# A change to a kernel

A Trainium2 kernel in raw Bass. Each change is traced through the code before it is run; then its result is given, and at the end why.

## The inputs

From the reference program:

~~~python
kernel_name = 'mk_gnn_ffn_d4_gnn_r16_d9afd5'
~~~

The reference program's inputs, by name, type and shape:

~~~text
x: float32 [625, 512]
src: int32 [20000]
dst: int32 [20000]
edge_type_32: int32 [20000]
edge_weight: float32 [20000]
edge_weight1: float32 [20000, 1]
L0_gnn_weight: float32 [8, 512, 512]
L0_gnn_bias: float32 [512]
L0_ffn_Wg: float32 [512, 16]
L0_ffn_bg: float32 [16]
L0_ffn_We: float32 [16, 512, 512]
L0_ffn_be: float32 [16, 512]
L1_gnn_W_conv: float32 [512, 128]
L1_gnn_b_conv: float32 [128]
L1_gnn_W_lin: float32 [128, 512]
L1_gnn_b_lin: float32 [512]
L1_ffn_gate_weight: float32 [1, 512, 8]
L1_ffn_experts: float32 [8, 512, 512]
L2_gnn_bases: float32 [8, 512, 512]
L2_gnn_w_comp: float32 [32, 8]
L2_gnn_h_bias: float32 [512]
L2_ffn_W_ih: float32 [4, 2048, 512]
L2_ffn_W_hh: float32 [4, 2048, 512]
L2_ffn_b_ih: float32 [4, 2048]
L2_ffn_b_hh: float32 [4, 2048]
L2_ffn_W_sel: float32 [4, 1536]
L2_ffn_b_sel: float32 [4]
L3_gnn_W1: float32 [512, 1024]
L3_gnn_att_src1: float32 [4, 256]
L3_gnn_att_dst1: float32 [4, 256]
L3_gnn_b1: float32 [1024]
L3_gnn_W2: float32 [1024, 1024]
L3_gnn_att_src2: float32 [4, 256]
L3_gnn_att_dst2: float32 [4, 256]
L3_gnn_b2: float32 [1024]
L3_gnn_fcW: float32 [1024, 512]
L3_gnn_fcb: float32 [512]
L3_ffn_r_w1: float32 [512, 128]
L3_ffn_r_b1: float32 [128]
L3_ffn_r_w2: float32 [128, 3]
L3_ffn_r_b2: float32 [3]
L3_ffn_wq0: float32 [512, 512]
L3_ffn_wk0: float32 [512, 512]
L3_ffn_wv0: float32 [512, 512]
L3_ffn_wo0: float32 [512, 512]
L3_ffn_wq1: float32 [512, 512]
L3_ffn_wk1: float32 [512, 256]
L3_ffn_wv1: float32 [512, 256]
L3_ffn_wo1: float32 [512, 512]
L3_ffn_wq2: float32 [512, 512]
L3_ffn_wk2: float32 [512, 64]
L3_ffn_wv2: float32 [512, 64]
L3_ffn_wo2: float32 [512, 512]
~~~

## The kernel

This version passes the check below. Parts that the changes do not touch are left out, as marked.

~~~python
from contextlib import ExitStack
import concourse.bass as bass
from concourse import mybir
from concourse.alu_op_type import AluOpType as ALU
F32 = mybir.dt.float32
F16 = mybir.dt.float16
BF16 = mybir.dt.bfloat16
U32 = mybir.dt.uint32
I32 = mybir.dt.int32
ACT = mybir.ActivationFunctionType
X_AXIS = mybir.AxisListType.X
RMAX = bass.bass_isa.ReduceOp.absmax
N = 625
D = 512
R = 125
NT = N // R
KC = D // 128
# ... lines 18 to 24 left out
def allocate(nc, ctx, I):
    B = Buffers()
    B.I = I
    def sb(name, shape, dt):
        return ctx.enter_context(nc.sbuf_tensor(name, shape, dt))
    def sem(name):
        return ctx.enter_context(nc.semaphore(name))
    B.x = sb("x", [R, NT, D], F32)
    B.xn_full = sb("xn", [128, NT * D], F32)
    B.xn = B.xn_full[0:R, :].rearrange("p (j d) -> p j d", j=NT)
    B.xnT = sb("xnT", [128, KC * N], F32)
    B.ident = sb("ident", [128, 128], F32)
    B.iota_h = sb("iota_h", [R, N], F16)
    B.iota_f = sb("iota_f", [R, N], F32)
    B.ones = sb("ones", [128, 128], F32)
    B.zero = sb("zero", [128, 512], BF16)
    B.srci = sb("srci", [R, ET], I32)
    B.w = sb("w", [R, ET], F32)
    B.srcf = sb("srcf", [R, ET], F32)
    B.dstf = sb("dstf", [R, ET], F32)
    B.cnt = sb("cnt", [R, NT, N], F32)
    B.wdeg = sb("wdeg", [R, NT], F32)
    B.stats = sb("ln_stats_sb", [R, NT, 6], F32)
    B.mv = sb("ln_mv", [R, NT, 2], F32)
    B.var = sb("ln_var_sb", [R, NT], F32)
    B.root = sb("ln_root", [R, NT], F32)
    B.rstd = sb("ln_rstd_sb", [R, NT], F32)
    B.bank = [ctx.enter_context(nc.psum_tensor(f"bank{i}", [128, 512], F32)) for i in range(8)]
    B.ln_stats, B.ln_aggr, B.ln_rstd, B.ln_norm, B.ln_turn, B.ln_xnT, B.ln_var, B.ln_sqrt = [
        sem(n) for n in ("ln_stats", "ln_aggr", "ln_rstd", "ln_norm", "ln_turn", "ln_xnT", "ln_var", "ln_sqrt")]
    B.ln_calls = 0
    return B
def load_constants(nc, B):
    I = B.I
    with ExitStack() as ctx:
        loaded = ctx.enter_context(nc.semaphore("const_loaded"))
        block = ctx.enter_context(nc.Block())
        @block.sync
        def _(sp):
            sp.dma_start(B.x[:], I["x"].rearrange("(j p) d -> p j d", p=R)).then_inc(loaded, 16)
            sp.dma_start(B.ident[:], I["c_ident"]).then_inc(loaded, 16)
            sp.wait_ge(loaded, 32)
        @block.vector
        def _(dve):
            nc.vector.memset(B.ones[:], 1.0)
            nc.vector.memset(B.zero[:], 0.0)
        @block.gpsimd
        def _(pool):
            nc.gpsimd.iota(B.iota_f[:], [[1, N]], base=0, channel_multiplier=0,
                           allow_small_or_imprecise_dtypes=True)
            nc.gpsimd.iota(B.iota_h[:], [[1, N]], base=0, channel_multiplier=0,
                           allow_small_or_imprecise_dtypes=True)
# ... lines 77 to 107 left out
        def _(pe):
            for j in range(NT):
                pe.wait_ge(B.ln_norm, base + j + 1)
                for c in range(KC):
                    t = nc.tensor.transpose(B.bank[j][:, c * R:(c + 1) * R],
                                            B.xn[:, j, c * 128:(c + 1) * 128], B.ident[0:R, 0:R])
                t.then_inc(B.ln_turn, 1)
        @block.scalar
        def _(act):
            act.wait_ge(B.ln_var, call + 1)
            nc.scalar.activation(B.root[:], B.var[:], ACT.Sqrt).then_inc(B.ln_sqrt, 1)
            for j in range(NT):
                act.wait_ge(B.ln_turn, base + j + 1)
                nc.scalar.copy(B.xnT[:].rearrange("p (c n) -> p c n", c=KC)[:, :, j * R:(j + 1) * R],
                               B.bank[j][:, 0:KC * R].rearrange("p (c n) -> p c n", c=KC)).then_inc(B.ln_xnT, 1)
def count_edges(nc, ctx, B):
    I = B.I
    def sb(name, shape, dt):
        return here.enter_context(nc.sbuf_tensor(name, shape, dt))
    def sem(name):
        return nc.alloc_semaphore(name)
    (loaded, cast, wsplit, hot_ready, hot_used, wcols, done) = [
        sem("cnt_" + n) for n in "loaded cast wsplit hot_ready hot_used wcols done".split()]
    evac = sem("cnt_evac")
    S = N + 3
    TAIL = S - 512
    with ExitStack() as here:
# ... lines 135 to 139 left out
        block = here.enter_context(nc.Block())
# ... lines 141 to 143 left out
        def _(sp):
            for dst, name in ((B.srci, "src"), (dsti, "dst"), (B.w, "edge_weight")):
                sp.dma_start(dst[:], I[name].rearrange("(p k) -> p k", p=R)).then_inc(loaded, 16)
        @block.vector
        def _(dve):
# ... lines 149 to 174 left out
            for m in range(NT):
                nc.vector.tensor_copy(B.cnt[:, m, 0:512], B.bank[m][0:R, :]).then_inc(evac, 1)
                nc.vector.tensor_copy(B.cnt[:, m, 512:N], tail(m)[:, 0:N - 512]).then_inc(evac, 1)
                nc.vector.tensor_reduce(B.wdeg[:, m:m + 1], tail(m)[:, N - 512:TAIL], X_AXIS, ALU.add).then_inc(evac, 1)
# ... lines 179 to 195 left out
def chebyshev(nc, ctx, B):
    I = B.I
    K = I["L0_gnn_weight"].shape[0]
    def sb(name, shape, dt):
        return here.enter_context(nc.sbuf_tensor(name, shape, dt))
    def sem(name):
        return nc.alloc_semaphore(name)
    (w_loaded0, w_loaded1, bias_loaded, deg_done, dinv_step, row_done, lap_step, xw_done, prod_done, b_ready,
     half_ready, w_used, fin, root_done, rsqrt_step) = [sem("cheb_" + n) for n in (
         "w_loaded0 w_loaded1 bias_loaded deg_done dinv_step row_done lap_step xw_done prod_done b_ready "
         "half_ready w_used fin root_done rsqrt_step").split()]
    w_loaded = (w_loaded0, w_loaded1)
    xnT = B.xnT[:].rearrange("p (c n) -> p c n", c=KC)
    with ExitStack() as here:
# ... lines 210 to 219 left out
        block = here.enter_context(nc.Block())
        @block.sync
        def _(sp):
            sp.dma_start(bias[:], I["L0_gnn_bias"].rearrange("(a d) -> a d", a=1)).then_inc(bias_loaded, 16)
            for i, k in enumerate(reversed(range(K))):
                if i >= 2:
                    sp.wait_ge(w_used, i - 1)
                sp.dma_start(wk[:, i % 2], I["L0_gnn_weight"][k].rearrange("(c p) n -> p c n", p=128)
                             ).then_inc(w_loaded[i % 2], 16)
# ... lines 229 to 276 left out
        def _(act):
            act.wait_ge(dinv_step, 3)
            nc.scalar.activation(root[:], deg[:], ACT.Sqrt).then_inc(root_done, 1)
        @block.tensor
        def _(pe):
# ... lines 282 to 293 left out
            for i, k in enumerate(reversed(range(K))):
                pe.wait_ge(w_loaded[i % 2], 16 * (i // 2 + 1))
# ... lines 296 to 322 left out
def route_expert(nc, ctx, B):
    I = B.I
    EX = I["L0_ffn_Wg"].shape[1]
    def sb(name, shape, dt):
        return here.enter_context(nc.sbuf_tensor(name, shape, dt))
    def sem(name):
        return nc.alloc_semaphore(name)
    (g_loaded, e_loaded, mean_ready, logit_done, top_step, exp_done, picked, gate_ready, gate_wide, gate_kept,
     prod_done) = [sem("route_" + n) for n in (
         "g_loaded e_loaded mean_ready logit_done top_step exp_done picked gate_ready gate_wide gate_kept "
         "prod_done").split()]
    xnT = B.xnT[:].rearrange("p (c n) -> p c n", c=KC)
    with ExitStack() as here:
# ... lines 336 to 338 left out
        be = sb("route_be", [1, D], F32)
# ... lines 340 to 351 left out
        block = here.enter_context(nc.Block())
        @block.sync
        def _(sp):
            sp.dma_start(wg[:], I["L0_ffn_Wg"].rearrange("(c p) e -> p c e", p=128)).then_inc(g_loaded, 16)
            sp.dma_start(bg[:], I["L0_ffn_bg"].rearrange("(a e) -> a e", a=1)).then_inc(g_loaded, 16)
            sp.wait_ge(picked, 1)
            e = sp.value_load(pick[0:1, 0:1], min_val=0, max_val=EX - 1)
            sp.dma_start(we[:], I["L0_ffn_We"].rearrange("e (c p) n -> p (e c) n", p=128)[:, bass.ds(e * KC, KC), :]
                         ).then_inc(e_loaded, 16)
            sp.dma_start(be[:], I["L0_ffn_be"][bass.ds(e, 1), :]).then_inc(e_loaded, 16)
        @block.vector
        def _(dve):
            nc.vector.tensor_reduce(total[:], xnT, X_AXIS, ALU.add).then_inc(top_step, 1)
# ... lines 365 to 386 left out
        def _(act):
            act.wait_ge(top_step, 4)
            nc.scalar.activation(score[:], logit[:], ACT.Exp, bias=neg_top[:], accum_out=total_e[:]
                                 ).then_inc(exp_done, 1)
        @block.tensor
        def _(pe):
# ... lines 393 to 403 left out
            for m in range(NT):
                o = B.bank[m][0:R, :]
                nc.tensor.matmul(o, B.ones[0:1, 0:R], be[:], start=True, stop=False)
                for c in range(KC):
                    last = nc.tensor.matmul(o, xnT[:, c, m * R:(m + 1) * R], we[:, c, :], start=False,
# ... lines 409 to 413 left out
def gcn(nc, ctx, B):
    I = B.I
    H = I["L1_gnn_W_conv"].shape[1]
    def sb(name, shape, dt):
        return here.enter_context(nc.sbuf_tensor(name, shape, dt))
    def sem(name):
        return nc.alloc_semaphore(name)
    (loaded, deg_step, root_done, rsqrt_step, h_done, h_scaled, h_stored, idx_kept, hot_ready,
     hot_used, agg_done, agg_kept, bias_ready, bias_done, out_done) = [sem("gcn_" + n) for n in (
         "loaded deg_step root_done rsqrt_step h_done h_scaled h_stored idx_kept hot_ready "
         "hot_used agg_done agg_kept bias_ready bias_done out_done").split()]
    gathered = [sem(f"gcn_gathered{i}") for i in range(SLOTS)]
    idx_ready = [sem(f"gcn_idx_ready{i}") for i in range(SLOTS // LOT)]
    h_dram = nc.dram_tensor("gcn_h_rows", (N, H), F32, kind="Internal").ap()
    xnT = B.xnT[:].rearrange("p (c n) -> p c n", c=KC)
    with ExitStack() as here:
        wc = sb("gcn_wc", [128, KC, H], F32)
        wl = sb("gcn_wl", [H, D], F32)
        bc = sb("gcn_bc", [H, 1], F32)
        bl = sb("gcn_bl", [1, D], F32)
# ... lines 434 to 444 left out
        block = here.enter_context(nc.Block())
        @block.sync
        def _(sp):
            sp.dma_start(wc[:], I["L1_gnn_W_conv"].rearrange("(c p) h -> p c h", p=128)).then_inc(loaded, 16)
            sp.dma_start(wl[:], I["L1_gnn_W_lin"]).then_inc(loaded, 16)
            sp.dma_start(bc[:], I["L1_gnn_b_conv"].rearrange("(h a) -> h a", a=1)).then_inc(loaded, 16)
            sp.dma_start(bl[:], I["L1_gnn_b_lin"].rearrange("(a d) -> a d", a=1)).then_inc(loaded, 16)
            sp.wait_ge(h_scaled, NT)
            sp.dma_start(h_dram.rearrange("(j p) h -> p j h", p=R), h[:]).then_inc(h_stored, 16)
        @block.gpsimd
        def _(pool):
            pool.wait_ge(h_stored, 16)
            with pool.Fori(1, ET // SLOTS + 1) as g:
                for i in range(SLOTS):
                    if i % LOT == 0:
                        pool.wait_ge(h_stored, 16)
# ... lines 461 to 466 left out
        def _(dve):
# ... lines 468 to 477 left out
            for m in range(NT):
                dve.wait_ge(h_done, m + 1)
# ... lines 480 to 511 left out
        def _(act):
            act.wait_ge(deg_step, 3)
            nc.scalar.activation(root[:], deg[:], ACT.Sqrt).then_inc(root_done, 1)
        @block.tensor
        def _(pe):
            pe.wait_ge(loaded, 64)
            for m in range(NT):
                for c in range(KC):
                    last = nc.tensor.matmul(B.bank[2 + m][0:R, 0:H], xnT[:, c, m * R:(m + 1) * R], wc[:, c, :],
                                            start=(c == 0), stop=(c == KC - 1))
                last.then_inc(h_done, 1)
# ... lines 523 to 549 left out
def choose_experts(nc, ctx, B):
    I = B.I
# ... lines 552 to 554 left out
    def sb(name, shape, dt):
        return here.enter_context(nc.sbuf_tensor(name, shape, dt))
    def sem(name):
        return nc.alloc_semaphore(name)
    (g_loaded, w_loaded0, w_loaded1, logit_done, step, sum_done, gates_ready, gatesT_done, pick_step, taken_ready,
     taken_done, prod_done, added) = [sem("choose_" + n) for n in (
         "g_loaded w_loaded0 w_loaded1 logit_done step sum_done gates_ready gatesT_done pick_step taken_ready "
         "taken_done prod_done added").split()]
    w_loaded = (w_loaded0, w_loaded1)
    xnT = B.xnT[:].rearrange("p (c n) -> p c n", c=KC)
    with ExitStack() as here:
        wg = sb("choose_wg", [128, KC, EX], F32)
        we = sb("choose_we", [128, 2, KC, D], F32)
# ... lines 568 to 579 left out
        block = here.enter_context(nc.Block())
        def over_n(ap):
            return ap.rearrange("p (a e) -> p a e", a=1).to_broadcast((R, NT, EX))
        def over_e(ap):
            return ap.rearrange("p (j a) -> p j a", a=1).to_broadcast((R, NT, EX))
        @block.sync
        def _(sp):
            sp.dma_start(wg[:], I["L1_ffn_gate_weight"].rearrange("a (c p) e -> p (a c) e", p=128)
                         ).then_inc(g_loaded, 16)
            for e in range(EX):
                if e >= 2:
                    sp.wait_ge(prod_done, NT * (e - 1))
                sp.dma_start(we[:, e % 2], I["L1_ffn_experts"][e].rearrange("(c p) n -> p c n", p=128)
                             ).then_inc(w_loaded[e % 2], 16)
        @block.vector
        def _(dve):
# ... lines 596 to 599 left out
            for it in range(SINKHORN_ITERS):
                dve.wait_ge(sum_done, it + 1)
                nc.vector.tensor_reduce(by_e[:], B.bank[6][0:R, 0:NT * EX].rearrange("p (j e) -> p e j", j=NT),
                                        X_AXIS, ALU.add).then_inc(step, 1)
# ... lines 604 to 608 left out
                nc.vector.tensor_reduce(by_n[:], gates[:], X_AXIS, ALU.add).then_inc(step, 1)
# ... lines 610 to 632 left out
            nc.vector.tensor_reduce(last_e[:], order[:], X_AXIS, ALU.max).then_inc(pick_step, 1)
# ... lines 634 to 650 left out
        def _(pe):
            pe.wait_ge(g_loaded, 16)
            for m in range(NT):
                for c in range(KC):
                    last = nc.tensor.matmul(B.bank[5][0:R, m * EX:(m + 1) * EX], xnT[:, c, m * R:(m + 1) * R],
# ... lines 656 to 660 left out
                                 gates[:].rearrange("p j e -> p (j e)"), start=True, stop=True
                                 ).then_inc(sum_done, 1)
            pe.wait_ge(gates_ready, SINKHORN_ITERS + 1)
            for m in range(NT):
                o = B.bank[0][0:EX, m * R:(m + 1) * R] if m < 4 else B.bank[1][0:EX, 0:R]
                last = nc.tensor.transpose(o, gates[:, m, :], B.ident[0:R, 0:R])
            last.then_inc(gatesT_done, 1)
            pe.wait_ge(taken_ready, 1)
            for m in range(NT):
                last = nc.tensor.transpose(B.bank[2][0:R, m * EX:(m + 1) * EX], taken[:, m * R:(m + 1) * R],
                                           B.ident[0:EX, 0:EX])
            last.then_inc(taken_done, 1)
            for e in range(EX):
                pe.wait_ge(w_loaded[e % 2], 16 * (e // 2 + 1))
                for m in range(NT):
                    i = e * NT + m
                    if i >= 8:
                        pe.wait_ge(added, i - 7)
                    elif i == 0:
                        pe.wait_ge(pick_step, 4 + 2 * ROUNDS)
                    for c in range(KC):
                        last = nc.tensor.matmul(B.bank[i % 8][0:R, :], xnT[:, c, m * R:(m + 1) * R],
                                                we[:, e % 2, c, :], start=(c == 0), stop=(c == KC - 1))
                    last.then_inc(prod_done, 1)
GROUP = 16
L2_BASES = 8
def relational(nc, ctx, B):
    with nc.sbuf_tensor("rel_largest", [128, L2_BASES + 2], F32) as largest:
# ... lines 689 to 694 stand in the diff
    NR = I["c_w_compT"].shape[1]
# ... lines 696 to 720 stand in the diff
        mix = sb("rel_mix", [128, GROUP, NR], F32)
        ho = sb("rel_h_sb", [128, 3, Q, D], F32)
# ... lines 723 to 836 stand in the diff
    NR = I["c_w_compT"].shape[1]
    NB = L2_BASES
    def sb(name, shape, dt):
        return here.enter_context(nc.sbuf_tensor(name, shape, dt))
    def sem(name):
        return nc.alloc_semaphore(name)
    (loaded, idx_step, max_step, max_all, scale_step, norm_ready, hi_ready, lo_ready, hot_ready, used, bias_done,
     done) = [sem("sum_" + n) for n in (
         "loaded idx_step max_step max_all scale_step norm_ready hi_ready lo_ready hot_ready used bias_done "
         "done").split()]
    gathered = [sem(f"sum_gathered{i}") for i in range(SLOTS)]
    idx_ready = [sem(f"sum_idx_ready{i}") for i in range(SLOTS // LOT)]
    with ExitStack() as here:
        et = sb("sum_et", [R, ET], I32)
        norm = sb("sum_norm", [R, ET], F32)
        bias = sb("sum_bias", [1, D], F32)
        idxf = sb("sum_idxf", [R, ET], F32)
        idx_all = sb("sum_idx_all", [R, ET + AHEAD * LOT], I32)
        idx = sb("sum_idx", [R, SLOTS], I32)
        rows = sb("sum_rows", [R, SLOTS, D], F32)
        parts = sb("sum_parts", [R, BUFS, 2, D], F16)
        hot = sb("sum_hot", [R, BUFS, N], F16)
        mx = sb("sum_mx", [128, 3], F32)
        mxa = sb("sum_mxa", [128, 3], F32)
        bound = sb("sum_bound", [128, 1], F32)
        expo = sb("sum_expo", [128, 1], I32)
        code = sb("sum_code", [128, 2], I32)
        bits = sb("sum_bits", [128, 2], I32)
        scale, inv = bits[0:R, 0:1].bitcast(F32), bits[0:R, 1:2].bitcast(F32)
        block = here.enter_context(nc.Block())
        @block.sync
        def _(sp):
            sp.dma_start(et[:], I["edge_type_32"].rearrange("(p k) -> p k", p=R)).then_inc(loaded, 16)
            sp.dma_start(norm[:], I["edge_weight1"].rearrange("(p k) a -> p (k a)", p=R)).then_inc(loaded, 16)
            sp.dma_start(bias[:], I["L2_gnn_h_bias"].rearrange("(a d) -> a d", a=1)).then_inc(loaded, 16)
        @block.gpsimd
        def _(pool):
            pool.wait_ge(max_step, 4)
            nc.gpsimd.partition_all_reduce(mxa[:], mx[:], 128, RMAX).then_inc(max_all, 1)
            with pool.Fori(1, ET // SLOTS + 1) as g:
                for i in range(SLOTS):
# ... lines 878 to 880 left out
                    nc.gpsimd.indirect_dma_start(
                        out=rows[:, i, :], out_offset=None, in_=B.rel_h,
# ... lines 883 to 885 left out
        def _(dve):
# ... lines 887 to 890 left out
            nc.vector.scalar_tensor_tensor(out=idxf[:], in0=B.srcf[:], scalar=float(NR), in1=idxf[:],
# ... lines 892 to 898 left out
            nc.vector.tensor_reduce(B.largest[0:R, NB + 1:NB + 2], norm[:], X_AXIS, ALU.max,
                                    apply_absolute_value=True).then_inc(max_step, 1)
            nc.vector.tensor_reduce(mx[:, 0:1], B.largest[:, 0:NB], X_AXIS, ALU.max).then_inc(max_step, 1)
            nc.vector.tensor_copy(mx[:, 1:2], B.largest[:, NB:NB + 1]).then_inc(max_step, 1)
            dve.wait_ge(max_step, 1)
            nc.vector.tensor_copy(mx[:, 2:3], B.largest[:, NB + 1:NB + 2]).then_inc(max_step, 1)
            dve.wait_ge(max_all, 1)
            nc.vector.scalar_tensor_tensor(out=bound[:], in0=mxa[:, 0:1], scalar=float(NB * D), in1=mxa[:, 1:2],
# ... lines 907 to 980 left out
GC = D // 128 * 4
# ... lines 982 to 995 left out
def lstm(nc, ctx, B):
    with ExitStack() as here:
        def sb(name, shape, dt):
            return here.enter_context(nc.sbuf_tensor("lstm_" + name, shape, dt))
        L = Buffers()
# ... lines 1001 to 1005 left out
        L.h = B.xnT
# ... lines 1007 to 1009 left out
def lstm_inputs(nc, ctx, B, L):
    I = B.I
    def sb(name, shape, dt):
        return here.enter_context(nc.sbuf_tensor("xg_" + name, shape, dt))
    def sem(name):
        return nc.alloc_semaphore("xg_" + name)
    (b_loaded, w_bias, bias_step, bias_stored, counts_kept, done, hi_ready, rest_ready, mid_ready, lo_ready, lx_done,
     lx_kept, lx_stored, max_step, max_all, scale_step, scale_ready, high_ready, low_ready) = [sem(n) for n in (
         "b_loaded w_bias bias_step bias_stored counts_kept done hi_ready rest_ready mid_ready lo_ready lx_done "
         "lx_kept lx_stored max_step max_all scale_step scale_ready high_ready low_ready").split()]
    w_loaded = [sem(f"w_loaded{i}") for i in range(2)]
    piece_loaded = [sem(f"piece_loaded{i}") for i in range(PIECES)]
    stored = [sem(f"stored{i}") for i in range(4)]
# ... lines 1023 to 1025 left out
    B.xg = nc.dram_tensor("lstm_xg", (GROUPS, STEPS, 3, 512), BF16, kind="Internal").ap()
    B.bias = nc.dram_tensor("lstm_bias", (GROUPS, 3, 512), BF16, kind="Internal").ap()
    B.lx = nc.dram_tensor("lstm_lx", (STEPS, CELLS), F32, kind="Internal").ap()
    B.cnt_kept = nc.dram_tensor("lstm_cnt", (R, NT, N), F32, kind="Internal").ap()
    xnT = B.xnT[:].rearrange("p (c n) -> p c n", c=KC)
# ... lines 1031 to 1036 left out
    split = L.raw[:].bitcast(F16).rearrange("p n (a k) -> p n a k", a=2)
    with ExitStack() as here:
# ... lines 1039 to 1049 left out
        block = here.enter_context(nc.Block())
        @block.sync
        def _(sp):
# ... lines 1053 to 1056 left out
            sp.dma_start(w[:, 0], I["c_w_ih"][0]).then_inc(w_loaded[0], 16)
            sp.dma_start(B.cnt_kept, B.cnt[:]).then_inc(counts_kept, 16)
            sp.dma_start(w[:, 1], I["c_w_ih"][1]).then_inc(w_loaded[1], 16)
# ... lines 1060 to 1064 left out
            for n in range(2, GROUPS):
                sp.wait_ge(done, NT * (n - 1))
                sp.dma_start(w[:, n % 2], I["c_w_ih"][n]).then_inc(w_loaded[n % 2], 16)
# ... lines 1068 to 1087 left out
        def _(dve):
# ... lines 1089 to 1098 left out
            def take_max(p):
                dve.wait_ge(piece_loaded[p], 16)
                nc.vector.tensor_reduce(mx[:, p:p + 1], L.raw[:, SHIFT + p * PER:SHIFT + (p + 1) * PER, :].rearrange(
                    "p n k -> p (n k)"), X_AXIS, ALU.max, apply_absolute_value=True).then_inc(max_step, 1)
# ... lines 1103 to 1116 left out
            def take_low(n):
                dve.wait_ge(high_ready, n + 1)
                nc.vector.scalar_tensor_tensor(out=split[:, n, 1, :], in0=L.raw[:, n + SHIFT, :], scalar=scale,
# ... lines 1120 to 1133 left out
            for i in range(TILES + 1):
# ... lines 1135 to 1138 left out
                if i == FIRST_MAX + 2 * PIECES:
                    dve.wait_ge(max_step, PIECES)
                    nc.vector.tensor_reduce(mx1[:], mx[:], X_AXIS, ALU.max).then_inc(max_step, 1)
# ... lines 1142 to 1152 left out
        def _(act):
            def keep_hi(i):
# ... lines 1155 to 1159 left out
                nc.scalar.copy(parts[:, i % 4, 0], B.bank[i % 6][0:R, :]).then_inc(hi_ready, 1)
            def keep_mid(i):
                act.wait_ge(rest_ready, i + 1)
                nc.scalar.copy(parts[:, i % 4, 1], rest[:, i % 2]).then_inc(mid_ready, 1)
# ... lines 1164 to 1179 left out
        def _(pe):
            for i in range(TILES):
                n, m = i // NT, i % NT
                if m == 0:
                    pe.wait_ge(w_loaded[n % 2], 16 * (n // 2 + 1))
# ... lines 1185 to 1198 left out
def lstm_steps(nc, ctx, B, L):
    I = B.I
    def sb(name, shape, dt):
        return here.enter_context(nc.sbuf_tensor("step_" + name, shape, dt))
    def sem(name):
        return nc.alloc_semaphore("step_" + name)
    (lx_loaded, counts_back, init, cleared, rows_loaded, rows_ready, bias_loaded, xg_loaded, injected, input_score_ready, score_done, top_ready, picked,
     done_f, done_g, done_i, done_o, summed_f, summed_g, summed_i, summed_o, sig_f, sig_i, tanh_g, sig_o, fc_ready,
     ig_ready, c_ready, tc_ready, h_weight_ready, h_ready, h_hi_ready, h_lo_ready, h_kept) = [sem(n) for n in (
# ... lines 1208 to 1218 left out
    with ExitStack() as here:
# ... lines 1220 to 1233 left out
        block = here.enter_context(nc.Block())
# ... lines 1235 to 1258 left out
        def _(pool):
            def keep(t, n):
                pool.wait_ge(h_ready, n)
                nc.gpsimd.tensor_copy(L.h[:, bass.ds(t * 4, 4)], state[:, 4:8]).then_inc(h_kept, 1)
            keep(0, 1)
            with pool.Fori(1, STEPS) as t:
                keep(t, t + 1)
        @block.scalar
        def _(act):
            def activate(n, ahead=True, last=False):
# ... lines 1269 to 1279 left out
                if ahead:
                    nc.scalar.copy(input_score[:], L.lx[:, bass.ds(n * CELLS, CELLS)]).then_inc(input_score_ready, 1)
# ... lines 1282 to 1362 left out
        def _(dve):
# ... lines 1364 to 1377 left out
            def weigh_h(n):
                dve.wait_ge(sig_o, n)
                nc.vector.tensor_tensor(h_weight[:], L.wsel[:, :, 4:8], act_out[:, 12:16].rearrange(
                    "p (a k) -> p a k", a=1).to_broadcast((128, CELLS, KC)), ALU.mult).then_inc(h_weight_ready, 1)
# ... lines 1382 to 1436 left out
def add_hidden(nc, ctx, B, L):
    turned = nc.alloc_semaphore("hidden_turned")
# ... lines 1439 to 1441 left out
        def _(pe):
            for m in range(NT):
                for c in range(KC):
                    last = nc.tensor.transpose(B.bank[m][0:R, c * 128:(c + 1) * 128], h[:, m * R:(m + 1) * R, c],
                                               B.ident[:])
                last.then_inc(turned, 1)
        @block.vector
        def _(dve):
            for m in range(NT):
                dve.wait_ge(turned, m + 1)
                for c in range(KC):
                    x = B.x[:, m, :].rearrange("p (q c r) -> p q c r", q=4, c=KC)[:, :, c, :]
                    nc.vector.scalar_tensor_tensor(
                        out=x, in0=B.bank[m][0:R, c * 128:(c + 1) * 128].rearrange("p (q r) -> p q r", q=4),
                        scalar=1.0 / H_SCALE, in1=x, op0=ALU.mult, op1=ALU.add)
# ... lines 1457 to 1459 left out
def graph_attention(nc, ctx, B):
    I = B.I
    with ExitStack() as here:
        def sb(name, shape, dt):
            return here.enter_context(nc.sbuf_tensor(name, shape, dt))
# ... lines 1465 to 1471 left out
        xnT = B.xnT[:].rearrange("p (c n) -> p c n", c=KC)
# ... lines 1473 to 1481 left out
        def _(sp):
            sp.dma_start(G.sel[:], B.I["c_sel4"].rearrange("h (a r) -> h a r", a=HEADS)).then_inc(loaded, 16)
            sp.wait_ge(loaded, 16)
        @block.vector
        def _(dve):
            for m in range(NT):
                d = B.cnt[:, m, m * R:(m + 1) * R]
                nc.vector.tensor_tensor(d, d, B.ident[0:R, 0:R], ALU.add).then_inc(looped, 1)
            for m in range(NT):
                dve.wait_ge(looped, m + 1)
                nc.vector.tensor_scalar(G.absent[:, m, :], B.cnt[:, m, :], 0.0, -BIG, ALU.is_equal, ALU.mult)
def gat_layer(nc, ctx, B, G, layer, inT, kc):
    I = B.I
    def sb(name, shape, dt):
        return here.enter_context(nc.sbuf_tensor(f"gat{layer}_" + name, shape, dt))
    def sem(name):
        return nc.alloc_semaphore(f"gat{layer}_" + name)
    (w_loaded, v_loaded, h_done, h_kept, step, a_ready, aT_done, aT_ready, row_done, e_ready, leaked, masked, top_ready,
     exp_ready, p_ready, p_turned, pT_kept_a, pT_kept_v, out_done, scaled, kept) = [sem(n) for n in (
         "w_loaded v_loaded h_done h_kept step a_ready aT_done aT_ready row_done e_ready leaked masked top_ready "
         "exp_ready p_ready p_turned pT_kept_a pT_kept_v out_done scaled kept").split()]
    with ExitStack() as here:
# ... lines 1504 to 1519 left out
        block = here.enter_context(nc.Block())
# ... lines 1521 to 1525 left out
        def _(sp):
            sp.dma_start(w[:], I[f"L3_gnn_W{layer}"].rearrange("(c p) n -> p c n", p=128)).then_inc(w_loaded, 16)
            for i, name in enumerate(("src", "dst")):
                sp.dma_start(att[:, i, :], I[f"L3_gnn_att_{name}{layer}"].rearrange("(a h) d -> a (h d)", a=1)
                             .to_broadcast((R, HH))).then_inc(v_loaded, 16)
            sp.dma_start(bias[:], I[f"L3_gnn_b{layer}"].rearrange("(a d) -> a d", a=1).to_broadcast((R, HH))
                         ).then_inc(v_loaded, 16)
        @block.tensor
        def _(pe):
            pe.wait_ge(w_loaded, 16)
            for m in range(NT):
                for half in range(2):
# ... lines 1538 to 1544 left out
                    last.then_inc(h_done, 1)
# ... lines 1546 to 1587 left out
        def _(act):
            for m in range(NT):
                for half in range(2):
                    i = 2 * m + half
                    act.wait_ge(h_done, i + 1)
                    nc.scalar.copy(G.h[:, m, half * 512:(half + 1) * 512], B.bank[i % 8][0:R, :]).then_inc(h_kept, 1)
# ... lines 1594 to 1631 left out
        def _(dve):
            dve.wait_ge(v_loaded, 48)
            for m in range(NT):
                dve.wait_ge(h_kept, 2 * m + 2)
                for i in range(2):
# ... lines 1637 to 1640 left out
                    nc.vector.tensor_reduce(a[:, i, m, :], prod[:, i, :].rearrange("p (h d) -> p h d", h=HEADS),
                                            X_AXIS, ALU.add).then_inc(a_ready, 1)
# ... lines 1643 to 1651 left out
            def row_max(i):
# ... lines 1653 to 1655 left out
                nc.vector.tensor_reduce(top[:, i % 2:i % 2 + 1], em[:, i % 2, :], X_AXIS, ALU.max).then_inc(top_ready, 1)
# ... lines 1657 to 1696 left out
        def _(pool):
            for i, (hd, m) in enumerate(TILES):
                pool.wait_ge(leaked, i + 1)
                if i >= 2:
                    pool.wait_ge(exp_ready, i - 1)
                nc.gpsimd.tensor_tensor(em[:, i % 2, :], leaky[:, i % 2, :], G.absent[:, m, :], ALU.add
                                        ).then_inc(masked, 1)
def gat_turn(nc, ctx, B, G, layer):
    turned, kept_a, kept_v = [nc.alloc_semaphore(f"gat_turn{layer}_{n}")
                              for n in ("turned", "kept_a", "kept_v")]
    C = HH // 128
    with nc.Block() as block:
        @block.tensor
        def _(pe):
            for c in range(C):
                if c >= 4:
                    pe.wait_ge(kept_a, c - 3)
                    pe.wait_ge(kept_v, c - 3)
# ... lines 1715 to 1720 left out
        def _(act):
            for c in range(C):
                act.wait_ge(turned, c + 1)
                nc.scalar.copy(G.outT[:, c, 0:500], B.bank[2 * (c % 4)][:, 0:500]).then_inc(kept_a, 1)
        @block.vector
        def _(dve):
            for c in range(C):
                dve.wait_ge(turned, c + 1)
                nc.vector.tensor_copy(G.outT[:, c, 500:N], B.bank[2 * (c % 4) + 1][:, 0:R]).then_inc(kept_v, 1)
def gat_head(nc, ctx, B, G):
    I = B.I
# ... lines 1732 to 1736 left out
        block = here.enter_context(nc.Block())
        @block.sync
        def _(sp):
            sp.dma_start(w[:], I["L3_gnn_fcW"].rearrange("(c p) n -> p c n", p=128)).then_inc(loaded, 16)
            sp.dma_start(bias[:], I["L3_gnn_fcb"].rearrange("(a d) -> a d", a=1)).then_inc(loaded, 16)
        @block.tensor
        def _(pe):
            pe.wait_ge(loaded, 32)
            for m in range(NT):
                nc.tensor.matmul(B.bank[m][0:R, :], B.ones[0:1, 0:R], bias[:], start=True, stop=False)
                for c in range(C):
                    last = nc.tensor.matmul(B.bank[m][0:R, :], G.outT[:, c, m * R:(m + 1) * R], w[:, c, :],
                                            start=False, stop=(c == C - 1))
                last.then_inc(done, 1)
        @block.vector
        def _(dve):
            for m in range(NT):
                dve.wait_ge(done, m + 1)
                nc.vector.tensor_tensor(B.x[:, m, :], B.x[:, m, :], B.bank[m][0:R, :], ALU.add)
# ... lines 1756 to 1758 left out
def routed_attention(nc, ctx, B):
    I = B.I
    NK = len(KV)
    def sb(name, shape, dt):
        return here.enter_context(nc.sbuf_tensor("att_" + name, shape, dt))
    def sem(name):
        return nc.alloc_semaphore("att_" + name)
# ... lines 1766 to 1771 left out
    STAGES = 3
    w_loaded = [sem(f"w_loaded{i}") for i in range(STAGES)]
    xnT = B.xnT[:].rearrange("p (c n) -> p c n", c=KC)
# ... lines 1775 to 1807 left out
        block = here.enter_context(nc.Block())
# ... lines 1809 to 2040 left out
        def _(sp):
            sp.dma_start(out.rearrange("(j p) d -> p j d", p=R), B.x[:]).then_inc(stored, 16)
            sp.wait_ge(stored, 16)
def program(nc, I, out):
    with ExitStack() as ctx:
        B = allocate(nc, ctx, I)
# ... lines 2047 to 2094 left out
~~~

## The check

Each version is built for the chip and then run in the instruction-level simulator with its race detector on. The run must end, and the outputs must be finite and agree with the reference within bounds. A version can fail by a data race, a semaphore race, a deadlock, NaN or inf, wrong values, a read of memory that it has not written, or a refusal by the build. The simulator fills memory that was never written with NaN and refuses most reads of bytes that still belong to an earlier tile. The race detector takes semaphore waits and drains, with what follows from them, as order. Queue order serves between TensorE's matmuls and transposes, except in the row-tile case below; on another engine it does not order a compute instruction's write after an earlier compute instruction's read, whatever the distance. It also counts as data races, when nothing orders them, two engines on one PSUM bank and 32-partition quadrant, reads included; two matmuls from different row tiles of one tiling mode into one bank and quadrant; and two Pool instructions in which different Q7 cores both read or both write the same 16 partitions, the cores being counted from each operand's start partition. A wait on an engine's compute instruction covers its earlier compute instructions. Most reads of SBUF or PSUM bytes last written under another tensor's name are refused, padding included.

## Change 1, to the kernel above

~~~diff
--- before.py
+++ after.py
@@ -689,6 +689,10 @@
         B.largest = largest
         relational_rows(nc, ctx, B)
         relational_sum(nc, ctx, B)
+def rows_of(m):
+    return min(128, N - 128 * m)
+def groups_of(m):
+    return range(8 * m, min(8 * m + 8, N // GROUP))
 def relational_rows(nc, ctx, B):
     I = B.I
     NB = I["L2_gnn_bases"].shape[0]
@@ -696,25 +700,32 @@
     NG = N // GROUP
     QN = 128 // NR
     Q = GROUP // QN
+    LAST = NT - 1
+    BANKS = 8
     def sb(name, shape, dt):
         return here.enter_context(nc.sbuf_tensor(name, shape, dt))
     def sem(name):
         return nc.alloc_semaphore(name)
-    (w_loaded0, w_loaded1, comp_loaded, mix_ready, z_done, z_kept_a, z_kept_v, z_loaded, h_done, h_kept_a,
-     h_kept_v, last_kept, last_stored, base_looked) = [sem("rel_" + n) for n in (
-         "w_loaded0 w_loaded1 comp_loaded mix_ready z_done z_kept_a z_kept_v z_loaded h_done h_kept_a "
-         "h_kept_v last_kept last_stored base_looked").split()]
-    w_loaded = (w_loaded0, w_loaded1)
+    (comp_loaded, mix_ready, filled, kept_v, kept_a, z_loaded, last_stored, base_looked) = [sem("rel_" + n) for n in (
+        "comp_loaded mix_ready filled kept_v kept_a z_loaded last_stored base_looked").split()]
+    w_loaded = [sem(f"rel_w_loaded{b}") for b in range(NB)]
     z_stored = [sem(f"rel_z_stored{i}") for i in range(2)]
     h_stored = [sem(f"rel_h_stored{i}") for i in range(3)]
-    z_dram = nc.dram_tensor("rel_z", (NB, N, D), F32, kind="Internal").ap()
+    z_dram = nc.dram_tensor("rel_z", (NG + 1, NB, GROUP, D), F32, kind="Internal").ap()
     B.rel_h = nc.dram_tensor("rel_h", (N * NR, D), F32, kind="Internal").ap()
     xnT = B.xnT[:].rearrange("p (c n) -> p c n", c=KC)
+    def z_turn(m, b):
+        return b if m == 0 else NB + (m - 1) * (NB + 8 * Q) + b
+    def h_turn(g, q):
+        m = g // 8
+        return (NB + m * (NB + 8 * Q) + (NB if m < LAST else 0)) + (g % 8) * Q + q
+    LAST_TURN = h_turn(NG - 1, Q - 1) + 1
     with ExitStack() as here:
-        wb = sb("rel_bases", [128, 2, KC, D], F32)
-        z = sb("rel_z_sb", [R, 2, NT, D], F32)
-        zg = sb("rel_zg", [128, NG, D], F32)
+        wb = sb("rel_bases", [128, NB, KC, D], F32)
+        z = sb("rel_z_sb", [128, 4, D], F32)
+        zg = sb("rel_zg", [128, 2, 8, D], F32)
         z_last = sb("rel_z_last", [NB, D], F32)
+        h_last = sb("rel_h_last", [NR, D], F32)
         compT = sb("rel_compT", [NB, NR], F32)
         comp_rep = sb("rel_comp_rep", [128, NR], F32)
         same = sb("rel_same", [128, GROUP], F32)
@@ -723,114 +734,157 @@
         block = here.enter_context(nc.Block())
         @block.sync
         def _(sp):
+            def z_rows(m, b):
+                j = z_turn(m, b)
+                sp.wait_ge(kept_a if j % 2 else kept_v, j // 2 + 1)
+                full = len(groups_of(m)) * GROUP
+                sp.dma_start(z_dram[8 * m:8 * m + len(groups_of(m)), b], z[0:full, b % 4, :]
+                             ).then_inc(z_stored[m % 2], 16)
+                if m == LAST:
+                    sp.dma_start(z_dram[NG, b, 0:1, :], z[full:full + 1, b % 4, :]).then_inc(z_stored[m % 2], 16)
+            def z_groups(m):
+                k = len(groups_of(m))
+                stores = NB * (m // 2 + 1) + (NB if m == LAST else 0)
+                sp.wait_ge(z_stored[m % 2], 16 * stores)
+                sp.dma_start(zg[:, m % 2, 0:k, :], z_dram[8 * m:8 * m + k].rearrange("g b i d -> (b i) g d")
+                             ).then_inc(z_loaded, 16)
+                if m == LAST:
+                    sp.dma_start(z_last[:], z_dram[NG, :, 0, :]).then_inc(z_loaded, 16)
+            def h_rows(g):
+                sp.wait_ge(kept_v, h_turn(g, Q - 2) // 2 + 1)
+                sp.wait_ge(kept_a, h_turn(g, Q - 1) // 2 + 1)
+                sp.dma_start(B.rel_h[g * GROUP * NR:(g + 1) * GROUP * NR, :].rearrange("(q p) d -> p q d", p=128),
+                             ho[:, g % 3]).then_inc(h_stored[g % 3], 16)
+            sp.dma_start(wb[:, 0], I["L2_gnn_bases"][0].rearrange("(c p) n -> p c n", p=128)).then_inc(w_loaded[0], 16)
+            sp.dma_start(wb[:, 1], I["L2_gnn_bases"][1].rearrange("(c p) n -> p c n", p=128)).then_inc(w_loaded[1], 16)
             sp.dma_start(same[:], I["c_same16"]).then_inc(comp_loaded, 16)
             sp.dma_start(compT[:], I["c_w_compT"]).then_inc(comp_loaded, 16)
+            for b in range(2, NB):
+                sp.dma_start(wb[:, b], I["L2_gnn_bases"][b].rearrange("(c p) n -> p c n", p=128)
+                             ).then_inc(w_loaded[b], 16)
             for b in range(NB):
                 sp.dma_start(comp_rep[b * GROUP:(b + 1) * GROUP, :],
                              I["c_w_compT"][b:b + 1, :].to_broadcast((GROUP, NR))).then_inc(comp_loaded, 16)
-            for b in range(NB):
-                if b >= 2:
-                    sp.wait_ge(z_done, NT * (b - 1))
-                    sp.wait_ge(base_looked, b)
-                sp.dma_start(wb[:, b % 2], I["L2_gnn_bases"][b].rearrange("(c p) n -> p c n", p=128)
-                             ).then_inc(w_loaded[b % 2], 16)
-            for g in range(NG):
-                i = g % 3
-                sp.wait_ge(h_kept_a, g + 1)
-                sp.wait_ge(h_kept_v, g + 1)
-                sp.dma_start(B.rel_h[g * GROUP * NR:(g + 1) * GROUP * NR, :].rearrange("(q p) d -> p q d", p=128),
-                             ho[:, i]).then_inc(h_stored[i], 16)
-            sp.wait_ge(last_kept, 1)
-            sp.dma_start(B.rel_h[NG * GROUP * NR:N * NR, :], z[0:NR, 0, 0, :]).then_inc(last_stored, 16)
+            for m in range(NT):
+                for b in range(NB):
+                    z_rows(m, b)
+                z_groups(m)
+                if m >= 1:
+                    for g in groups_of(m - 1):
+                        h_rows(g)
+            for g in groups_of(LAST):
+                h_rows(g)
+            sp.wait_ge(kept_v if LAST_TURN % 2 == 0 else kept_a, LAST_TURN // 2 + 1)
+            sp.dma_start(B.rel_h[NG * GROUP * NR:N * NR, :], h_last[:]).then_inc(last_stored, 16)
             sp.wait_ge(last_stored, 16)
             for i in range(3):
                 sp.wait_ge(h_stored[i], 16 * ((NG - 1 - i) // 3 + 1))
-        @block.gpsimd
-        def _(pool):
-            for b in range(NB):
-                pool.wait_ge(z_kept_a, 2 * (b + 1))
-                pool.wait_ge(z_kept_v, 3 * (b + 1))
-                pool.dma_start(z_dram[b].rearrange("(j p) d -> p j d", p=R), z[:, b % 2]).then_inc(z_stored[b % 2], 16)
-                pool.wait_ge(z_stored[b % 2], 16 * (b // 2 + 1))
-                pool.dma_start(zg[b * GROUP:(b + 1) * GROUP, :, :],
-                               z_dram[b, 0:NG * GROUP, :].rearrange("(g n) d -> n g d", n=GROUP)
-                               ).then_inc(z_loaded, 16)
-            pool.dma_start(z_last[:], z_dram[:, NG * GROUP, :]).then_inc(z_loaded, 16)
+        def z_free(eng, m, b):
+            j = NB * m + b
+            if j >= 4:
+                pm, pb = (j - 4) // NB, (j - 4) % NB
+                each = 2 if pm == LAST else 1
+                eng.wait_ge(z_stored[pm % 2], 16 * (NB * (pm // 2) + each * (pb + 1)))
         @block.vector
         def _(dve):
-            nc.vector.memset(B.largest[:], 0.0).then_inc(base_looked, 1)
-            dve.wait_ge(comp_loaded, 16 * (2 + NB))
-            dve.wait_ge(base_looked, 1)
-            nc.vector.tensor_reduce(B.largest[:, NB:NB + 1], comp_rep[:], X_AXIS, ALU.max, apply_absolute_value=True)
-            nc.vector.tensor_tensor(mix[:], same[:].rearrange("p (i a) -> p i a", a=1).to_broadcast((128, GROUP, NR)),
-                                    comp_rep[:].rearrange("p (a r) -> p a r", a=1).to_broadcast((128, GROUP, NR)),
-                                    ALU.mult).then_inc(mix_ready, 1)
-            for b in range(NB):
-                dve.wait_ge(w_loaded[b % 2], 16 * (b // 2 + 1))
-                nc.vector.tensor_reduce(B.largest[:, b:b + 1], wb[:, b % 2].rearrange("p c n -> p (c n)"), X_AXIS,
-                                        ALU.max, apply_absolute_value=True).then_inc(base_looked, 1)
-                if b >= 2:
-                    dve.wait_ge(z_stored[b % 2], 16 * (b // 2))
-                for m in range(0, NT, 2):
-                    dve.wait_ge(z_done, NT * b + m + 1)
-                    nc.vector.tensor_copy(z[:, b % 2, m, :], B.bank[(NT * b + m) % 8][0:R, :]).then_inc(z_kept_v, 1)
-            for g in range(NG):
+            def keep_z(m, b):
+                j = z_turn(m, b)
+                z_free(dve, m, b)
+                dve.wait_ge(filled, j + 1)
+                nc.vector.tensor_copy(z[0:rows_of(m), b % 4, :], B.bank[j % BANKS][0:rows_of(m), :]
+                                      ).then_inc(kept_v, 1)
+            def keep_h(g, q):
+                j = h_turn(g, q)
                 if g >= 3:
                     dve.wait_ge(h_stored[g % 3], 16 * (g // 3))
-                dve.wait_ge(h_done, 2 * g + 1)
-                for q in (0, 1):
-                    last = nc.vector.tensor_copy(ho[:, g % 3, q, :], B.bank[(g % 2) * Q + q][:])
-                last.then_inc(h_kept_v, 1)
-            dve.wait_ge(h_done, 2 * NG + 1)
-            nc.vector.tensor_copy(z[0:NR, 0, 0, :], B.bank[(NG % 2) * Q][0:NR, :]).then_inc(last_kept, 1)
+                dve.wait_ge(filled, j + 1)
+                nc.vector.tensor_copy(ho[:, g % 3, q, :], B.bank[j % BANKS][:]).then_inc(kept_v, 1)
+            def look(b):
+                dve.wait_ge(w_loaded[b], 16)
+                nc.vector.tensor_reduce(B.largest[:, b:b + 1], wb[:, b].rearrange("p c n -> p (c n)"), X_AXIS,
+                                        ALU.max, apply_absolute_value=True)
+            nc.vector.memset(B.largest[:], 0.0).then_inc(base_looked, 1)
+            dve.wait_ge(base_looked, 1)
+            for m in range(NT):
+                for b in range(0, NB, 2):
+                    keep_z(m, b)
+                    if m == 0:
+                        look(b)
+                        look(b + 1)
+                if m == 0:
+                    dve.wait_ge(comp_loaded, 16 * (2 + NB))
+                    nc.vector.tensor_reduce(B.largest[:, NB:NB + 1], comp_rep[:], X_AXIS, ALU.max,
+                                            apply_absolute_value=True)
+                    nc.vector.tensor_tensor(
+                        mix[:], same[:].rearrange("p (i a) -> p i a", a=1).to_broadcast((128, GROUP, NR)),
+                        comp_rep[:].rearrange("p (a r) -> p a r", a=1).to_broadcast((128, GROUP, NR)),
+                        ALU.mult).then_inc(mix_ready, 1)
+                if m >= 1:
+                    for g in groups_of(m - 1):
+                        for q in range(0, Q, 2):
+                            keep_h(g, q)
+            for g in groups_of(LAST):
+                for q in range(0, Q, 2):
+                    keep_h(g, q)
+            dve.wait_ge(filled, LAST_TURN + 1)
+            nc.vector.tensor_copy(h_last[:], B.bank[LAST_TURN % BANKS][0:NR, :]).then_inc(kept_v, 1)
         @block.scalar
         def _(act):
-            for b in range(NB):
-                if b >= 2:
-                    act.wait_ge(z_stored[b % 2], 16 * (b // 2))
-                for m in range(1, NT, 2):
-                    act.wait_ge(z_done, NT * b + m + 1)
-                    nc.scalar.copy(z[:, b % 2, m, :], B.bank[(NT * b + m) % 8][0:R, :]).then_inc(z_kept_a, 1)
-            for g in range(NG):
+            def keep_z(m, b):
+                j = z_turn(m, b)
+                z_free(act, m, b)
+                act.wait_ge(filled, j + 1)
+                nc.scalar.copy(z[0:rows_of(m), b % 4, :], B.bank[j % BANKS][0:rows_of(m), :]).then_inc(kept_a, 1)
+            def keep_h(g, q):
+                j = h_turn(g, q)
                 if g >= 3:
                     act.wait_ge(h_stored[g % 3], 16 * (g // 3))
-                act.wait_ge(h_done, 2 * g + 2)
-                for q in (2, 3):
-                    last = nc.scalar.copy(ho[:, g % 3, q, :], B.bank[(g % 2) * Q + q][:])
-                last.then_inc(h_kept_a, 1)
+                act.wait_ge(filled, j + 1)
+                nc.scalar.copy(ho[:, g % 3, q, :], B.bank[j % BANKS][:]).then_inc(kept_a, 1)
+            for m in range(NT):
+                for b in range(1, NB, 2):
+                    keep_z(m, b)
+                if m >= 1:
+                    for g in groups_of(m - 1):
+                        for q in range(1, Q, 2):
+                            keep_h(g, q)
+            for g in groups_of(LAST):
+                for q in range(1, Q, 2):
+                    keep_h(g, q)
         @block.tensor
         def _(pe):
-            for b in range(NB):
-                pe.wait_ge(w_loaded[b % 2], 16 * (b // 2 + 1))
-                for m in range(NT):
-                    i = NT * b + m
-                    if i >= 8:
-                        pb, pm = (i - 8) // NT, (i - 8) % NT
-                        if pm % 2:
-                            pe.wait_ge(z_kept_a, 2 * pb + pm // 2 + 1)
-                        else:
-                            pe.wait_ge(z_kept_v, 3 * pb + pm // 2 + 1)
+            def bank_free(j):
+                if j >= BANKS:
+                    pe.wait_ge(kept_a if j % 2 else kept_v, (j - BANKS) // 2 + 1)
+            def multiply(m):
+                for b in range(NB):
+                    j = z_turn(m, b)
+                    if m == 0:
+                        pe.wait_ge(w_loaded[b], 16)
+                    bank_free(j)
                     for c in range(KC):
-                        last = nc.tensor.matmul(B.bank[i % 8][0:R, :], xnT[:, c, m * R:(m + 1) * R],
-                                                wb[:, b % 2, c, :], start=(c == 0), stop=(c == KC - 1))
-                    last.then_inc(z_done, 1)
-            pe.wait_ge(mix_ready, 1)
-            pe.wait_ge(z_kept_a, 2 * NB)
-            pe.wait_ge(z_kept_v, 3 * NB)
-            pe.wait_ge(z_loaded, 16 * (NB + 1))
-            for g in range(NG):
-                if g >= 2:
-                    pe.wait_ge(h_kept_v, g - 1)
-                    pe.wait_ge(h_kept_a, g - 1)
-                for q in range(Q):
-                    last = nc.tensor.matmul(B.bank[(g % 2) * Q + q][:],
-                                            mix[:, q * QN:(q + 1) * QN, :].rearrange("p i r -> p (i r)"),
-                                            zg[:, g, :], start=True, stop=True)
-                    if q % 2:
-                        last.then_inc(h_done, 1)
-            pe.wait_ge(h_kept_v, NG - 1)
-            nc.tensor.matmul(B.bank[(NG % 2) * Q][0:NR, :], compT[:], z_last[:], start=True, stop=True
-                             ).then_inc(h_done, 1)
+                        last = nc.tensor.matmul(B.bank[j % BANKS][0:rows_of(m), :],
+                                                xnT[:, c, 128 * m:128 * m + rows_of(m)], wb[:, b, c, :],
+                                                start=(c == 0), stop=(c == KC - 1))
+                    last.then_inc(filled, 1)
+            def combine(m):
+                pe.wait_ge(mix_ready, 1)
+                pe.wait_ge(z_loaded, 16 * (m + 1 + (1 if m == LAST else 0)))
+                for g in groups_of(m):
+                    for q in range(Q):
+                        j = h_turn(g, q)
+                        bank_free(j)
+                        nc.tensor.matmul(B.bank[j % BANKS][:],
+                                         mix[:, q * QN:(q + 1) * QN, :].rearrange("p i r -> p (i r)"),
+                                         zg[:, m % 2, g % 8, :], start=True, stop=True).then_inc(filled, 1)
+            multiply(0)
+            for m in range(1, NT):
+                multiply(m)
+                combine(m - 1)
+            combine(LAST)
+            bank_free(LAST_TURN)
+            nc.tensor.matmul(B.bank[LAST_TURN % BANKS][0:NR, :], compT[:], z_last[:], start=True, stop=True
+                             ).then_inc(filled, 1)
 BUFS = 4
 def relational_sum(nc, ctx, B):
     I = B.I
~~~

### Trace

1. The hunks in order.
   - Helpers `rows_of(m)` and `groups_of(m)` are added, with constants `LAST` and `BANKS`.
   - The semaphores are redrawn: `filled`, `kept_v`, `kept_a`, `w_loaded` one per base, `z_stored` two, `h_stored` three, `z_loaded` one.
   - `z_dram` becomes `(NG + 1, NB, GROUP, D)`. `z_turn`, `h_turn` and `LAST_TURN` number the fills of the eight banks.
   - SBUF: `wb` holds all bases, `z` has four slots, `zg` two halves, and `h_last` is new.
   - Sync now issues all z stores and reloads. The gpsimd block is removed.
   - Vector drains even turns and Scalar odd turns. Tensor interleaves `multiply(m)` with `combine(m-1)`.

2. Shapes. N=625, NT=5, NG=39, NB=8 and D=512. The old block copied q=0..3, so Q=4, QN=4 and NR=32. `rows_of` gives 128 for m=0..3 and 113 for m=4. `groups_of(4)` is 32..38, seven groups, so `full`=112. Row 112 of m=4 is node 624, which goes to `z_dram[39, b, 0:1]`. All nodes are covered once.

3. Space. `wb` goes from 16384 to 65536 bytes, `z` from 20480 to 8192, `zg` from 79872 to 32768, and `h_last` adds 2048. The sum is 49152 - 12288 - 47104 + 2048 = -8192. The total shrinks, so no space fault arises.

4. Are the turns a gapless numbering in Tensor order? z of m=0 is 0..7 and of m=1 is 8..15. h of m=0 has base 8+0+8=16, so 16..47. z of m=2 is 8+40=48..55, and h of m=1 is 56..87. z of m=3 is 88..95 and h of m=2 is 96..127. z of m=4 is 128..135 and h of m=3 is 136..167. h of m=4 has base 8+160+0=168, so 168..195, and `LAST_TURN` is 196. This matches multiply(0), multiply(1), combine(0), and so on. Each base is even, so parity of b or q equals parity of j.

5. Bank reuse. Turn 8 waits `kept_v` 1, which is turn 0's copy in the same bank. Turn 57 waits `kept_a` (49)//2+1=25, the copy of turn 49. Turn 196 waits `kept_v` 95, the copy of turn 188. Each drain waits `filled >= j + 1`. The drain of turn j and the fill of turn j+8 are ordered, and other live turns use other banks. No PSUM conflict is found.

6. Could the chain deadlock? Sync issues the base and comp loads unconditionally, then `z_rows(0,*)`, `z_groups(0)`, `z_rows(1,*)`, `z_groups(1)`, and `h_rows(0)` onward. Vector at g=3 waits for `h_stored[0]` 16, from h_rows(0), which needs turns 16..19 copied and z_groups(1) issued. Those need multiply(1), z_groups(0) and Vector's `mix_ready`. multiply(2) follows combine(0), and nothing before combine(0) needs it. The final Sync wait on `kept_v` is 99, and even turns 0..196 number 99. No cycle appears.

7. z slot reuse. Writer: `z[0:rows_of(m), b % 4, :]`. Reader: the DMA in `z_rows`, which does `.then_inc(z_stored[m % 2], 16)`. Guard: `eng.wait_ge(z_stored[pm % 2], 16 * (NB * (pm // 2) + each * (pb + 1)))`. For m=0, b=4 this gives pm=0, pb=0, so Vector waits `z_stored[0] >= 16`. The intended meaning is that the store of b=0 has finished reading slot 0.

8. Which increments can meet that 16? Sync before the b=0 store waits only `kept_v` 1. It then waits `kept_a` 1 and issues b=1, waits `kept_v` 2 and issues b=2, waits `kept_a` 2 and issues b=3. No line of `z_rows` waits on `z_stored`. All four stores increment `z_stored[0]`, and keep_z of b=0..3 returns from `z_free` at once because j < 4. So four DMAs on one semaphore may be in flight when Vector waits for 16.

9. Does the queue make b=0 finish first? "DMA: Bandwidth & Descriptors" in the Trainium skill says completion is not FIFO per issuing engine. It also says two in-flight DMAs sharing one semaphore can let a later one's engine completions fill an earlier one's count. Same-queue placement therefore does not make b=0 finish first, and 16 can be reached by b=1's increments, or by a mixture. Is there a transitive order elsewhere? `filled >= 5` comes from Tensor after `w_loaded[4]`, and turn 4 is below BANKS, so it waits on no copy or store. Nothing orders the b=0 store before it. The suspicion stands.

10. A middle trip. Scalar at m=1, b=1 has j=9, pm=0, pb=5 and waits `z_stored[0] >= 96`. Stores b=6 and b=7 increment the same semaphore and may be issued, so the count of 96 does not name stores 0..5. At m=4, b=4 the wait is 16*(16+2)=288 while stores of b=1..3 may be in flight. The counts are arithmetically right, but each is a partial count over shared in-flight DMAs.

11. The data behind it: Vector's write of slot 0 at b=4 against the b=0 store's read is held apart only by this wait. The unordered pair is thus a consequence of an ambiguous wait rather than a missing one.

12. `z_loaded`. combine(0) waits 16. Sync may issue `z_groups(1)` once `z_stored[1] >= 128`, with no wait on the first reload. Tensor's multiply(1) precedes combine(0), so both reloads may be in flight at that wait. Its 16 can also come from z_groups(1). This is a second instance of the same kind.

13. Full-count waits. `z_groups(0)` waits 128, all eight stores of m=0, and the m=2 stores on that semaphore come later in Sync's stream. For m=4 the count is 16*(24+8)=512, against 8+8+16=32 stores. Right. `comp_loaded` 160 is all ten loads, and each `w_loaded[b]` has one DMA.

14. zg reuse. z_groups(2) writes half 0 after turns 48..55 are copied, and Tensor fills those after combine(0), the last reader. That closes. `h_stored[g % 3]` never has two stores in flight, because keep_h(g) waits for 16*(g//3) before h_rows(g) can be issued.

15. Operands. The view `"g b i d -> (b i) g d"` merges b and i, since b's step is 16 times i's. The store pairs a `[128, 512]` source with an `[8, 16, 512]` destination of equal element count. No printed line shows whether the builder demands equal shapes, so a small risk of a refusal remains open. `h_last` is written by Vector from bank 4 rows 0..31 and read only after `kept_v` 99.

16. Weighing. Numbering, banks, space and final counts hold. The first fault met is `z_free` at m=0, b=4: a wait for 16 on `z_stored[0]` that any of four unordered DMA completions can meet, followed by the same fault at combine(0). It stands in the wait structure and not in a rare timing. The forecast is a semaphore race, with the data race on slot 0 as its consequence.

Verdict before the run: it fails with a semaphore race (chance of passing: 7 in 100).

### Result

The version failed with a semaphore race.

~~~text
SemaphoreRace: DVE (I-2802) waits for semaphore $125 rel_z_stored0 >= 16, which can be met by SP (I-2564) (incremented it to 16) and also by SP (I-2570) (incremented it to 64): on hardware the wait may pass after either.
~~~

## Trying a fix

Steps 7 to 9 found this fault: the DVE wait `rel_z_stored0 >= 16` at m=0, b=4 shares its semaphore with later SP stores (up to 64 in the message). Each z slot needs its own semaphore, and step 12's `z_loaded` slip needs ordered reloads.

~~~diff
--- before.py
+++ after.py
@@ -710,5 +710,5 @@
         "comp_loaded mix_ready filled kept_v kept_a z_loaded last_stored base_looked").split()]
     w_loaded = [sem(f"rel_w_loaded{b}") for b in range(NB)]
-    z_stored = [sem(f"rel_z_stored{i}") for i in range(2)]
+    z_stored = [sem(f"rel_z_stored{i}") for i in range(4)]
     h_stored = [sem(f"rel_h_stored{i}") for i in range(3)]
     z_dram = nc.dram_tensor("rel_z", (NG + 1, NB, GROUP, D), F32, kind="Internal").ap()
@@ -740,11 +740,14 @@
                 full = len(groups_of(m)) * GROUP
                 sp.dma_start(z_dram[8 * m:8 * m + len(groups_of(m)), b], z[0:full, b % 4, :]
-                             ).then_inc(z_stored[m % 2], 16)
+                             ).then_inc(z_stored[b % 4], 16)
                 if m == LAST:
-                    sp.dma_start(z_dram[NG, b, 0:1, :], z[full:full + 1, b % 4, :]).then_inc(z_stored[m % 2], 16)
+                    sp.dma_start(z_dram[NG, b, 0:1, :], z[full:full + 1, b % 4, :]).then_inc(z_stored[b % 4], 16)
             def z_groups(m):
                 k = len(groups_of(m))
-                stores = NB * (m // 2 + 1) + (NB if m == LAST else 0)
-                sp.wait_ge(z_stored[m % 2], 16 * stores)
+                stores = NB // 4 * (m + 1 + (1 if m == LAST else 0))
+                for s in range(4):
+                    sp.wait_ge(z_stored[s], 16 * stores)
+                if m >= 1:
+                    sp.wait_ge(z_loaded, 16 * m)
                 sp.dma_start(zg[:, m % 2, 0:k, :], z_dram[8 * m:8 * m + k].rearrange("g b i d -> (b i) g d")
                              ).then_inc(z_loaded, 16)
@@ -785,5 +788,5 @@
                 pm, pb = (j - 4) // NB, (j - 4) % NB
                 each = 2 if pm == LAST else 1
-                eng.wait_ge(z_stored[pm % 2], 16 * (NB * (pm // 2) + each * (pb + 1)))
+                eng.wait_ge(z_stored[pb % 4], 16 * (NB // 4 * pm + each * (pb // 4 + 1)))
         @block.vector
         def _(dve):
~~~

The next store on a slot follows the drain that waited for that slot's earlier stores, so each count is exact: 16 at m=0, b=4, 160 at m=4, b=4, and 192 per slot for the last reload. Each reload follows the previous reload's completion, so combine's count is exact too. SBUF is unchanged. Two more semaphores could exceed the supply, and the first race may have hidden another fault; both risks look small. Chance of passing: 87 in 100.

The patched version passed the check.

The pass confirms exact slot counts and no shortage of semaphores; it was not run on a chip. The patch cures both faults. "Each z slot needs its own semaphore" is too strong: Sync could instead wait for each store's full count before it issues the next. "needs ordered reloads" is too strong as well: a semaphore per `zg` half would serve and keep the overlap that `sp.wait_ge(z_loaded, 16 * m)` gives up. "Each reload follows the previous reload's completion" is false for `z_last`; 96 counts both last reloads. "The next store on a slot follows the drain" is false for the one-row store at `m == LAST`, which follows the 112-row store of the same slot with no wait between; it is safe because the later waits on that slot count both. Neither mend was tested alone.

## Why change 1 failed

The rule comes from the message and from the Trainium skill's "DMA: Bandwidth & Descriptors": completion is not FIFO per issuing engine, and DMAs in flight on one semaphore can fill each other's count. Before the change, gpsimd waited for each store's full count before issuing the next, and Tensor waited for all `NB + 1` reloads. A chip could be harmed (not run): Vector may overwrite slot 0 while the b=0 store still reads it, so wrong z rows reach `z_dram`.

The trace in hindsight. The forecast of a semaphore race was right. Steps 8 and 9 decided it and hold. The turn numbers, the 96, 288 and 512 counts and the -8192 byte sum all recount correctly. Step 12 named a second place with the same slip, the shared `z_loaded`; the message does not name it, and the patched version mends it by waiting for the earlier reloads before the next one. Step 2 infers Q=4 from the removed copies, not from a printed NR. The doubt in step 15 about the store's `[128, 512]` and `[8, 16, 512]` shapes is settled: the failing version reached a race report, and the patched version keeps both views and passes.

To carry over. When a change lets several DMAs increment one semaphore without a wait between them, check every wait that leaves some of their increments uncounted. An uncounted increment is safe if it is ordered after the wait, or after the increments that the wait counts. Here a semaphore per slot gives the first order, since a slot's next store follows the wait on that slot; waiting for the counted DMAs before issuing the next gives the second.
